# A change to a kernel

A Trainium2 kernel in raw Bass. Each change is traced through the code before it is run; then its result is given, and at the end why.

## The inputs

The reference program's inputs, by name, type and shape:

~~~text
x: float32 [10000, 512]
src: int32 [20000]
dst: int32 [20000]
L0_gnn_Wl0: float32 [512, 512]
L0_gnn_bl0: float32 [512]
L0_gnn_Wr0: float32 [512, 512]
L0_gnn_a0: float32 [512]
L0_gnn_Wl1: float32 [512, 512]
L0_gnn_bl1: float32 [512]
L0_gnn_Wr1: float32 [512, 512]
L0_gnn_a1: float32 [512]
L0_gnn_Wl2: float32 [512, 512]
L0_gnn_bl2: float32 [512]
L0_gnn_Wr2: float32 [512, 512]
L0_gnn_a2: float32 [512]
L0_ffn_Wr: float32 [512, 8]
L0_ffn_br: float32 [8]
L0_ffn_W1: float32 [8, 512, 64]
L0_ffn_b1: float32 [8, 64]
L0_ffn_W2: float32 [8, 64, 512]
L0_ffn_b2: float32 [8, 512]
~~~

## The kernel

This version passes the check below. Parts that the changes do not touch are left out, as marked.

~~~python
from contextlib import ExitStack
import concourse.bass as bass
from concourse import mybir
ALU = mybir.AluOpType
ACT = mybir.ActivationFunctionType
AX = mybir.AxisListType
F32 = mybir.dt.float32
F32R = mybir.dt.float32r
BF16 = mybir.dt.bfloat16
I32 = mybir.dt.int32
U32 = mybir.dt.uint32
# ... lines 12 to 17 stand in the diff
    N, D = x.shape
    E = src.shape[0]
    X = W1.shape[0]
    F = W1.shape[2]
    C = D // P
    LAYERS = len(Wl)
    NT = -(-N // P)
    ET = -(-E // P)
    ER = E - (ET - 1) * P
    NR = N - (NT - 1) * P
    PAIRS = NT // 2
    assert D == 512 and X * F == 512 and X == 8 and NT == 2 * PAIRS + 1 and ET == 4 * PAIRS + 1
    EB = ET - P
    ZERO = ET * P
    BLOCKS = [(0, P), (1, EB)]
    def uses(slot):
# ... lines 34 to 39 stand in the diff
        def pb(name, shape, dt=F32):
            return ctx.enter_context(nc.psum_tensor(name, shape, dt))
        def sem(name):
            return ctx.enter_context(nc.semaphore(name))
        def sems(name, n):
            return [sem(f"{name}{k}") for k in range(n)]
# ... lines 46 to 61 stand in the diff
        lists = sb("lists", [P, 2 * ET])
        nodeI = sb("nodeI", [P, NT], I32)
        rdeg = sb("rdeg", [P, NT])
        small = sb("small", [P, 15])
        ixe, ixn, ixf = (small[:, k:k + n].bitcast(I32) for k, n in ((0, 4), (4, 2), (6, 4)))
        half, scrap = small[:, 10:11], small[0:1, 11:15]
        wgs = sb("wgs", [P, C, X])
        bgs = sb("bgs", [P, X])
        st = sb("st", [P, 2, 17])
        sm = sb("sm", [P, 2, 8 * X])
        LG, EX, TOP, CW, HIGH, LOW = (X * k for k in (0, 1, 2, 3, 4, 6))
        STAT, MEAN, VAR, RSTD, SHIFT, LOWEST, SUM, INV, IDX, TOPW = 0, 6, 7, 8, 9, 10, 11, 12, 13, 15
        op = sb("op", [P, 2, 8])
        LO, HI, DST, START, HEAD, BEGUN, NEXT, PREV = range(8)
        hTs0 = hTs[:, 0].rearrange("p c n -> p (c n)")
        hTs1 = hTs[:, 1].rearrange("p c n -> p (c n)")
# ... lines 78 to 84 stand in the diff
        onehot = hTs1.bitcast(BF16).rearrange("p (g n) -> p g n", g=4)
        mendM = hTs1[:, 0:2 * ET].rearrange("p (b t) -> p b t", b=2)
        openlo = [hTs1[:, 320:320 + P], outs[:, 3, 320:320 + P]]
        loT = outs[:, 3, 0:ET]
        hiT = outs[:, 3, ET:2 * ET]
        counts, colsum, starts, work = (outs[:, 2, 80 * k:80 * k + NT] for k in range(4))
        dstT = outs[:, 2, 320:320 + ET]
        def tmp(k, n=P):
            return res[:, NT - 8 + k // 4, (k % 4) * P:(k % 4) * P + n]
# ... lines 94 to 105 left out
        psT = [pb(f"psT{s}", [P, D]) for s in range(2)]
        psY = [pb(f"psY{s}", [P, D]) for s in range(2)]
        psS = [pb(f"psS{s}", [P, D]) for s in range(2)]
        psH = pb("psH", [P, D])
        psM = pb("psM", [P, D])
        ids_pad = sem("ids_pad")
        ids_in = sem("ids_in")
        const_set = sem("const_set")
# ... lines 114 to 119 stand in the diff
        lists_ps = sem("lists_ps")
        lists_set = sem("lists_set")
        plan_in = sem("plan_in")
        plan_ps = sem("plan_ps")
        plan_rp = sem("plan_rp")
        plan_hf = sem("plan_hf")
        plan_done = sem("plan_done")
        wy_in = sem("wy_in")
        wz_in = sem("wz_in")
        bvec_in = sem("bvec_in")
        avec_in = sem("avec_in")
# ... lines 131 to 134 left out
        vchain = sem("vchain")
        xn_ready = sems("xn_ready", 2)
        xT_ps = sems("xT_ps", 2)
        xT_sb = sems("xT_sb", 2)
        xT_kept = sems("xT_kept", 2)
        y_ps = sems("y_ps", 2)
        y_sb = sems("y_sb", 2)
# ... lines 142 to 148 left out
        edge_in = sems("edge_in", 4)
        hi_set = sems("hi_set", 4)
        lo_set = sems("lo_set", 4)
        sel_set = sems("sel_set", 4)
# ... lines 153 to 159 stand in the diff
        mend_g = sems("mend_g", 2)
        mend_ps = sem("mend_ps")
        mend_add = sem("mend_add")
        mend_st = sem("mend_st")
# ... lines 164 to 176 left out
        def all_turns(eng, signals, rounds, step=1):
            for slot, s in enumerate(signals):
                eng.wait_ge(s, rounds * uses(slot) * step)
        def turns(eng, n, fresh):
            if fresh:
                yield 0
            with eng.Fori(1 if fresh else 0, n) as i:
                yield i
        def each_pair(eng, step, fresh):
            for i in turns(eng, PAIRS, fresh):
# ... lines 187 to 192 stand in the diff
                    step(i, c)
            step(PAIRS, 0)
        def edge_blocks(eng):
# ... lines 196 to 202 stand in the diff
        START_SLOT = (1, 0)
        MEND_SLOT = (2, 3)
        def stored(eng, b, l):
            for g in range(4):
                n = P // 4 if b == 0 else uses(g)
                eng.wait_ge(seg_st[g], 16 * (l * uses(g) + n))
        def two_on(edges):
            return [(i, c + 2) for i, c in edges if not (isinstance(i, int) and 4 * i + c + 2 >= ET)]
        def rows_of(t, n=P):
# ... lines 212 to 217 stand in the diff
            t, s, n = at(i, c, 2)
            eng.wait_ge(read[s], rounds * uses(s) + n)
            r = NR if isinstance(t, int) and t == NT - 1 else P
            eng.dma_start(ring[0:r, s, :], x[rows_of(t, r)]).then_inc(signal[s], 16)
        @block.sync
        def _(sp):
            def load_w(buf, w, signal):
                sp.dma_start(buf[:, :, :], w.rearrange("(c p) n -> p c n", p=P)).then_inc(signal, 16)
            def load_row(buf, v, signal):
                sp.dma_start(buf[:, :], v.partition_broadcast(P)).then_inc(signal, 16)
            def store_y(i, c, k):
                t, s, n = at(i, c, 2)
                sp.wait_ge(y_sb[s], k * uses(s) + n + 1)
                sp.dma_start(y_d[rows_of(t)], outs[:, s, :]).then_inc(y_st[s], 16)
            sp.wait_ge(ids_pad, 2)
            for name, v in (("src", src), ("dst", dst)):
                sp.dma_start(int_rows(name, 0), v[0:P * P].rearrange("(t p) -> t p", p=P)).then_inc(ids_in, 16)
                sp.dma_start(int_rows(name, 1)[0:EB - 1], v[P * P:E - ER].rearrange("(t p) -> t p", p=P))\
                  .then_inc(ids_in, 16)
                sp.dma_start(int_rows(name, 1)[EB - 1:EB, 0:ER], v[E - ER:E].rearrange("(t p) -> t p", p=ER))\
                  .then_inc(ids_in, 16)
            load_w(wy, Wl[0], wy_in)
            for k in range(4):
                sp.dma_start(b2raw[k * X:(k + 1) * X, :], b2).then_inc(b2_in, 16)
            sp.wait_ge(zero_set, 1)
# ... lines 243 to 260 stand in the diff
                    stored(sp, b, l)
                    if b == 0:
                        sp.wait_ge(seg_ps[START_SLOT[b]], (l + 1) * uses(START_SLOT[b]))
                    sp.dma_start(rows[0:r, START_SLOT[b], :], starts_d[b * P:b * P + r]).then_inc(mend_in[b], 16)
# ... lines 265 to 270 stand in the diff
                if l + 1 == LAYERS:
                    sp.wait_ge(mend_st, 32 * LAYERS)
                    for c in range(2):
# ... lines 274 to 285 stand in the diff
                    load_w(wz, W2.rearrange("e f d -> (e f) d"), wz_in)
            def store_out(i, c, r=P):
                t, s, n = at(i, c, 2)
                sp.wait_ge(o_sb[s], n + 1)
                sp.dma_start(out[rows_of(t, r)], kept(t, r)).then_inc(o_st[s], 16)
            for c in (2, 3):
                load_x(sp, 0, c, outs, var_in, 1, xe_in)
            for i in turns(sp, PAIRS - 2, True):
                for c in range(2):
                    load_x(sp, i, c + 4, outs, var_in, 1, xe_in)
# ... lines 296 to 301 left out
            sp.wait_ge(zero_st, 16)
        @block.gpsimd
        def _(pool):
# ... lines 305 to 319 left out
            pool.memset(first[0:1, :], 1.0).then_inc(const_set, 1)
# ... lines 321 to 339 left out
            def gather_edge(i, c, l):
                t, g, n = at(i, c, 4)
                used = l * uses(g) + n
                pool.wait_ge(seg_ps[g], used)
                pool.tensor_copy(ixe[:, g:g + 1], col(srcT, t)).then_inc(ix_e[g], 1)
                pool.wait_ge(ix_e[g], used + 1)
                pool.indirect_dma_start(out=rows[:, g, :], out_offset=None, in_=y_d,
                                        in_offset=bass.IndirectOffsetOnAxis(ap=ixe[:, g:g + 1], axis=0),
                                        bounds_check=i + (NT * P - 1 + c)).then_inc(edge_in[g], 16)
            def gather_node(i, c, l, read=xn_ready):
                t, s, n = at(i, c, 2)
                used = l * uses(s) + n
                pool.wait_ge(read[s], (uses(s) if read is var_in else (l + 1) * uses(s)) + n)
                pool.tensor_copy(ixn[:, s:s + 1], col(nodeI, t)).then_inc(ix_n[s], 1)
                pool.wait_ge(ix_n[s], used + 1)
# ... lines 355 to 357 left out
            for l in range(LAYERS):
# ... lines 359 to 365 left out
                for b, r in BLOCKS:
                    stored(pool, b, l)
                    g = MEND_SLOT[b]
                    pool.wait_ge(seg_ps[g], (l + 1) * uses(g))
                    last = P * P - 1 if b == 0 else ZERO
                    pool.indirect_dma_start(out=rows[0:r, g, :], out_offset=None, in_=s_d[0:last + 1],
                                            in_offset=bass.IndirectOffsetOnAxis(ap=ixf[0:r, b:b + 1], axis=0),
                                            bounds_check=last).then_inc(mend_g[b], 16)
# ... lines 374 to 387 left out
            def scale_shift(i, c):
# ... lines 389 to 391 left out
                pool.tensor_tensor(st[:, s, SHIFT:SHIFT + 1], st[:, s, MEAN:MEAN + 1], st[:, s, RSTD:RSTD + 1],
                                   ALU.mult).then_inc(shift_in[s], 1)
# ... lines 394 to 402 left out
        def _(pe):
            def transposes(dest, tile, signal=None):
                for c in range(C):
                    mm = pe.transpose(dest[:, c * P:(c + 1) * P], tile[:, c * P:(c + 1) * P], ident[:, :])
                if signal is not None:
                    mm.then_inc(signal, 1)
            def product(dest, xT, w, signal=None, last=True):
                for c in range(C):
                    mm = pe.matmul(dest, xT[:, c, :], w[:, c, :], start=(c == 0), stop=(last and c == C - 1))
                if signal is not None:
                    mm.then_inc(signal, 1)
            def turn_lists():
                pe.wait_ge(rows_set, 1)
                for b, r in BLOCKS:
                    for k, name in enumerate(("src", "lo", "hi", "head")):
                        mm = pe.transpose(psS[b][:, k * P:k * P + r], flt_rows(name, b)[0:r, :], ident[0:r, 0:r])
                    mm.then_inc(lists_ps, 1)
            def x_transpose(i, c, k):
                t, s, n = at(i, c, 2)
# ... lines 422 to 465 stand in the diff
                pe.matmul(psM[:, P:P + NT], ones, counts, start=True, stop=True)
                pe.matmul(psM[:, 2 * P:2 * P + ET], first, dstT, start=True, stop=True)
                for b, r in BLOCKS:
                    mm = pe.transpose(psH[:, (1 + b) * P:(1 + b) * P + r], openlo[b][0:r, :], ident[0:r, 0:r])
                mm.then_inc(plan_ps, 1)
            def plan_heads():
                pe.wait_ge(plan_rp, 1)
                for b, r in BLOCKS:
                    mm = pe.matmul(psS[b][0:r, 0:NT], openlo[b][:, 0:r], starts, start=True, stop=True)
# ... lines 475 to 483 stand in the diff
                before = (g + 2) % 4
                pe.wait_ge(seg_sb[before], l * uses(before) + n + (g >= 2))
                pe.wait_ge(sel_set[g], used + 1)
                pe.wait_ge(hi_set[g], used + 1)
                pe.wait_ge(lo_set[g], used + 1)
                pe.matmul(psS[g % 2][:, :], sel[:, g, :], highs[:, g, :], start=True, stop=False)
                pe.matmul(psS[g % 2][:, :], sel[:, g, :], lows[:, g, :], start=False, stop=True)\
# ... lines 491 to 499 stand in the diff
                if l == 0:
                    plan_heads()
                for node, edges in edge_blocks(pe):
                    z_product(*node, l)
# ... lines 504 to 507 left out
                for b, r in BLOCKS:
                    for kb, kr in BLOCKS[b:]:
                        pe.wait_ge(mend_in[kb], 16 * (l + 1))
                        mm = pe.matmul(psS[b][0:r, :], mendM[0:kr, kb, b * P:b * P + r],
                                       rows[0:kr, START_SLOT[kb], :], start=(kb == b), stop=(kb == 1))
                    mm.then_inc(mend_ps, 1)
# ... lines 514 to 524 stand in the diff
                product(psM[:, 0:X], xTs[:, s], wgs, lg_ps[s])
            def up(i, c):
                t, s, n = at(i, c, 2)
                pe.wait_ge(hg_sb[s], n)
                product(psY[s][:, :], xTs[:, s], wy, y_ps[s])
            def hidden_turn(i, c, first=False):
                t, s, n = at(i, c, 2)
                _, so, no = at(i, c - 1, 2)
                pe.wait_ge(hg_sb[s], n + 1)
                if not first:
                    pe.wait_ge(hT_sb[so], no + 1)
                    pe.wait_ge(cw_sb[so], no + 1)
# ... lines 537 to 540 left out
            def down(i, c, first=False):
                t, s, n = at(i, c, 2)
                _, so, no = at(i, c - 1, 2)
                if not first:
                    pe.wait_ge(o_sb[so], no + 1)
                pe.wait_ge(hT_sb[s], n + 1)
                product(psH[:, :], hTs[:, s], wz, last=False)
                pe.wait_ge(cw_sb[s], n + 1)
                pe.matmul(psH[:, :], cwT[:, s, :], b2s[:, :], start=False, stop=True).then_inc(o_ps[s], 1)
            pe.wait_ge(small_in, 32)
            x_turn(0, 0)
            all_turns(pe, z_sb, LAYERS)
            router(0, 0, True)
            pe.wait_ge(wy_in, 16 * (LAYERS + X))
# ... lines 555 to 561 stand in the diff
                    x_turn(i, c + 1)
                    router(i, c)
                    hidden_turn(i, c - 1, start)
                    up(i, c)
# ... lines 566 to 575 left out
        def _(act):
            def copy(o, i_, signal):
                act.activation(o, i_, ACT.Copy).then_inc(signal, 1)
# ... lines 579 to 596 stand in the diff
                copy(highs[:, g, :], rows[:, g, :], hi_set[g])
            def take_sums(i, c, l):
                t, g, n = at(i, c, 4)
# ... lines 600 to 626 stand in the diff
                        take_sums(*e, l)
                    for e in two_on(edges)[2:]:
                        high(*e, l)
                for node, edges in edge_blocks(act):
                    block_of(node, edges)
            def take_xT(i, c):
                t, s, n = at(i, c, 2)
                act.wait_ge(xT_ps[s], LAYERS * uses(s) + n + 1)
                act.wait_ge(y_ps[s], LAYERS * uses(s) + n)
                copy(xTs[:, s].rearrange("p c n -> p (c n)"), psT[s][:, :], xT_sb[s])
# ... lines 637 to 642 left out
            def norm(i, c):
                t, s, n = at(i, c, 2)
                act.wait_ge(shift_in[s], n + 1)
                act.activation(rows[:, 2 + s, :], kept(t), ACT.Identity, scale=st[:, s, RSTD:RSTD + 1],
                               bias=st[:, s, SHIFT:SHIFT + 1]).then_inc(xn_ready[s], 1)
# ... lines 648 to 655 left out
            act.wait_ge(mend_ps, 2 * LAYERS)
# ... lines 657 to 675 left out
        def _(dve):
            done = [0]
            def link(ins):
                done[0] += 1
                ins.then_inc(vchain, 1)
                dve.wait_ge(vchain, done[0])
            def linker(tile, per):
                k = [0]
                base = done[0]
                def one(ins):
                    k[0] += 1
                    ins.then_inc(vchain, 1)
                    dve.wait_ge(vchain, tile * per + (base + k[0]))
                    assert k[0] <= per
                return one
            def copy(o, i_):
                return dve.tensor_copy(o, i_)
            def split_dst():
                dve.wait_ge(ids_in, 96)
                for b, r in BLOCKS:
                    dve.tensor_scalar(int_rows("lo", b)[0:r], int_rows("dst", b)[0:r], P - 1, None,
                                      ALU.bitwise_and).then_inc(vchain, 1)
                    dve.tensor_scalar(int_rows("hi", b)[0:r], int_rows("dst", b)[0:r], 7, None,
                                      ALU.arith_shift_right).then_inc(vchain, 1)
                    dve.tensor_copy(flt_rows("dst", b)[0:r], int_rows("dst", b)[0:r]).then_inc(vchain, 1)
                    dve.tensor_copy(flt_rows("src", b)[0:r], int_rows("src", b)[0:r]).then_inc(vchain, 1)
                done[0] += 8
                dve.wait_ge(vchain, done[0])
            def set_heads():
                dve.wait_ge(const_set, 10)
                for b, r in BLOCKS:
                    val, dstf = flt_rows("val", b), flt_rows("dst", b)
                    dve.tensor_copy(flt_rows("lo", b)[0:r], int_rows("lo", b)[0:r]).then_inc(vchain, 1)
                    dve.tensor_copy(flt_rows("hi", b)[0:r], int_rows("hi", b)[0:r]).then_inc(vchain, 1)
                    dve.memset(val[0:r, 0:1], 0.0).then_inc(vchain, 1)
                    dve.tensor_copy(op[0:r, b, DST:DST + 1], dstf[0:r, 0:1]).then_inc(vchain, 1)
                    dve.tensor_tensor(val[0:r, 1:P], dstf[0:r, 1:P], dstf[0:r, 0:P - 1], ALU.not_equal)\
                       .then_inc(vchain, 1)
                done[0] += 10
                dve.wait_ge(vchain, done[0])
                for b, r in BLOCKS:
                    val = flt_rows("val", b)
                    dve.tensor_copy(op[0:r, b, LO:LO + 1], flt_rows("lo", b)[0:r, 0:1]).then_inc(vchain, 1)
                    dve.tensor_copy(op[0:r, b, HI:HI + 1], flt_rows("hi", b)[0:r, 0:1]).then_inc(vchain, 1)
                    dve.tensor_tensor(val[0:r, 1:P], val[0:r, 1:P], iota[0:r, 1:P], ALU.mult).then_inc(vchain, 1)
                done[0] += 6
                dve.wait_ge(vchain, done[0])
# ... lines 723 to 726 left out
                dve.sem_inc(rows_set, 1)
            def take_lists():
                dve.wait_ge(lists_ps, 2)
                for b, r in BLOCKS:
                    for k, table in enumerate((srcT[:, :], loT, hiT, headT[:, :])):
                        dve.tensor_copy(table[:, b * P:b * P + r], psS[b][:, k * P:k * P + r]).then_inc(vchain, 1)
                done[0] += 8
                dve.wait_ge(vchain, done[0])
                dve.sem_inc(lists_set, 1)
            def split_b2():
# ... lines 737 to 743 left out
                dve.scalar_tensor_tensor(b2s[:, :], b2high, is_high, b2raw, ALU.mult, ALU.add).then_inc(b2_set, 1)
# ... lines 745 to 752 left out
            def variance(s):
                var = st[:, s, VAR:VAR + 1]
                dve.tensor_scalar(var, var, EPS, None, ALU.add).then_inc(var_in[s], 1)
# ... lines 756 to 759 left out
            def norm_x_end(i, c):
# ... lines 761 to 763 left out
                dve.tensor_scalar(rows[:, 2 + s, :], rows[:, s, :], st[:, s, MEAN:MEAN + 1],
                                  st[:, s, RSTD:RSTD + 1], ALU.subtract, ALU.mult).then_inc(xn_ready[s], 1)
            def one_hot(i, c):
                t, g, n = at(i, c, 4)
                dve.wait_ge(oh_used[g], n)
                dve.tensor_scalar(onehot[:, g, 0:P], iota[:, :], col(loT, t), None, ALU.is_equal)\
                   .then_inc(oh_set[g], 1)
                dve.tensor_scalar(onehot[:, g, P:P + NT], iota[:, 0:NT], col(hiT, t), None, ALU.is_equal)\
                   .then_inc(oh_set[g], 1)
# ... lines 773 to 778 stand in the diff
            take_lists()
            for c in range(4):
                one_hot(0, c)
            norm_x(0, 2, link)
            split_b2()
            done[0] -= 2 * 3
            with dve.Fori(1, PAIRS) as i:
# ... lines 786 to 793 left out
            def make_plan():
# ... lines 795 to 803 left out
                dve.sem_inc(plan_in, 1)
# ... lines 805 to 811 left out
                dve.sem_inc(plan_rp, 1)
# ... lines 813 to 830 left out
                dve.sem_inc(plan_done, 1)
            def take_z(i, c, l):
                t, s, n = at(i, c, 2)
                dve.wait_ge(z_ps[s], l * uses(s) + n + 1)
                dve.tensor_tensor(kept(t), psY[s][:, :], bvec[:, :], ALU.add).then_inc(z_sb[s], 1)
            def select(i, c, l):
                t, g, n = at(i, c, 4)
                dve.wait_ge(seg_ps[g], l * uses(g) + n)
                dve.tensor_scalar(sel[:, g, :], iota[:, :], col(headT, t), None, ALU.is_equal)\
                   .then_inc(sel_set[g], 1)
            def low(i, c, l):
                t, g, n = at(i, c, 4)
                dve.wait_ge(hi_set[g], l * uses(g) + n + 1)
                dve.tensor_tensor(lows[:, g, :], rows[:, g, :], highs[:, g, :].bitcast(F32), ALU.subtract)\
# ... lines 845 to 886 stand in the diff
                ta, _, na = at(i, c + 2, 2)
                a, v, q = rows[:, s, :], rows[:, 2 + s, :], outs[:, s, :]
                def stat(k, size=1):
                    return st[:, s, k:k + size]
                def gate(k, size=X):
                    return sm[:, s, k:k + size]
                if own:
                    dve.wait_ge(lg_ps[s], n + 1)
                    k_lg = step(dve.scalar_tensor_tensor(gate(LG), psM[:, 0:X], -1.0, bgs[:, :],
                                                         ALU.mult, ALU.subtract))
                if ahead:
                    dve.wait_ge(node_in[s], 16 * ((LAYERS - 1) * uses(s) + na + 1))
                    k_a = step(dve.scalar_tensor_tensor(a, a, col(rdeg, ta), kept(ta), ALU.mult, ALU.add))
                if own:
                    after(k_lg)
                    dve.tensor_reduce(stat(LOWEST), gate(LG), AX.X, ALU.min).then_inc(lg_sb[s], 1)
                if ahead:
                    after(k_a)
                    dve.wait_ge(xT_ps[s], LAYERS * uses(s) + na)
# ... lines 906 to 941 left out
                if own:
# ... lines 943 to 946 left out
                    dve.wait_ge(y_ps[s], LAYERS * uses(s) + n + 1)
# ... lines 948 to 955 left out
                    dve.scalar_tensor_tensor(h3, h3, 0.0, gate(CW).unsqueeze(2).to_broadcast([P, X, F]),
                                             ALU.max, ALU.mult).then_inc(hg_sb[s], 1)
                    after(k_high)
                    dve.tensor_tensor(low, twice, high, ALU.subtract).then_inc(cw_set[s], 1)
            def finish(i, c):
                t, s, n = at(i, c, 2)
                dve.wait_ge(o_ps[s], n + 1)
                dve.tensor_tensor(kept(t), psH[:, :], kept(t), ALU.add).then_inc(o_sb[s], 1)
            def numbered(turn, per, base):
                made = [0]
                def step(ins):
                    made[0] += 1
                    assert made[0] <= per
                    ins.then_inc(vchain, 1)
                    return made[0]
                def after(k):
                    dve.wait_ge(vchain, turn * per + (base + k))
# ... lines 973 to 977 left out
            dve.wait_ge(bvec_in, 16 * (LAYERS + 1))
# ... lines 979 to 1009 left out
~~~

## The check

Each version is built for the chip and then run in the instruction-level simulator with its race detector on. The run must end, and the outputs must be finite and agree with the reference within bounds. A version can fail by a data race, a semaphore race, a deadlock, NaN or inf, wrong values, a read of memory that it has not written, or a refusal by the build. The simulator fills memory that was never written with NaN and refuses most reads of bytes that still belong to an earlier tile. The race detector takes semaphore waits and drains, with what follows from them, as order. Queue order serves between TensorE's matmuls and transposes, except in the row-tile case below; on another engine it does not order a compute instruction's write after an earlier compute instruction's read, whatever the distance. It also counts as data races, when nothing orders them, two engines on one PSUM bank and 32-partition quadrant, reads included; two matmuls from different row tiles of one tiling mode into one bank and quadrant; and two Pool instructions in which different Q7 cores both read or both write the same 16 partitions, the cores being counted from each operand's start partition. A wait on an engine's compute instruction covers its earlier compute instructions. Most reads of SBUF or PSUM bytes last written under another tensor's name are refused, padding included.

## Change 1, to the kernel above

~~~diff
--- before.py
+++ after.py
@@ -12,6 +12,8 @@
 P = 128
 EPS = 1e-5
 FAR = 1 << 22
+STEP = 2.0 ** 12
+UNDER = 1.0 - 2.0 ** -13
 def at(i, c, ring):
     return i * ring + c, c % ring, i + c // ring
 def build(nc, x, src, dst, Wl, bl, Wr, al, Wg, bg, W1, b1, W2, b2, out):
@@ -34,6 +36,7 @@
         return PAIRS + (slot == 0)
     y_d = nc.dram_tensor("y_rows", (NT * P, D), F32, kind="Internal").ap()
     s_d = nc.dram_tensor("sum_rows", (ET * P + 1, D), F32, kind="Internal").ap()
+    b2_d = nc.dram_tensor("b2_rows", (4 * X, D), F32, kind="Internal").ap()
     with ExitStack() as ctx:
         def sb(name, shape, dt=F32):
             return ctx.enter_context(nc.sbuf_tensor(name, shape, dt))
@@ -46,16 +49,19 @@
         res = sb("res", [P, NT, D])
         wy_at = nc.sbuf_base
         wy = sb("wy", [P, C, D])
+        wz_at = nc.sbuf_base
         wz = sb("wz", [P, C, D])
         rows_at = nc.sbuf_base
         rows = sb("rows", [P, 4, D])
+        outs_at = nc.sbuf_base
         outs = sb("outs", [P, 4, D])
-        xTs = sb("xTs", [P, 2, C, P])
+        hw_at = nc.sbuf_base
+        hw = sb("hw", [P, C, D])
         hTs_at = nc.sbuf_base
         hTs = sb("hTs", [P, 2, C, P])
+        bvec_at = nc.sbuf_base
         bvec = sb("bvec", [P, D])
-        avec = sb("avec", [P, D])
-        b2s = sb("b2s", [4 * X, D], F32R)
+        acol = sb("acol", [P, 2, C])
         ident = sb("ident", [P, P])
         iota = sb("iota", [P, P])
         lists_at = nc.sbuf_base
@@ -78,7 +84,16 @@
         srcT = lists[:, 0:ET].bitcast(I32)
         headT = lists[:, ET:2 * ET]
         cwT = nc.alloc_sbuf_tensor_at("cwT", [4 * X, 2, P], F32R, offset=lists_at)
-        highs = nc.alloc_sbuf_tensor_at("highs", [P, 4, D], F32R, offset=wy_at)
+        highs = nc.alloc_sbuf_tensor_at("highs", [P, 4, D], F32R, offset=hw_at)
+        xTs = nc.alloc_sbuf_tensor_at("xTs", [P, 2, C, P], F32, offset=hw_at)
+        b2s = nc.alloc_sbuf_tensor_at("b2s", [4 * X, D], F32R, offset=hw_at + 8 * D)
+        avec = nc.alloc_sbuf_tensor_at("avec", [P, D], F32, offset=hw_at + 12 * D)
+        w_high = nc.alloc_sbuf_tensor_at("w_high", [P, C, D], F32R, offset=wy_at)
+        w_low = nc.alloc_sbuf_tensor_at("w_low", [P, C, D], F32R, offset=wz_at)
+        w_cross = nc.alloc_sbuf_tensor_at("w_cross", [P, C, D], F32R, offset=hw_at)
+        x_high = nc.alloc_sbuf_tensor_at("x_high", [P, D], F32R, offset=hTs_at)
+        x_low = nc.alloc_sbuf_tensor_at("x_low", [P, D], F32R, offset=bvec_at)
+        x_cross = nc.alloc_sbuf_tensor_at("x_cross", [P, 2, D], F32R, offset=outs_at + 8 * D)
         lows = nc.alloc_sbuf_tensor_at("lows", [P, 4, D], F32R, offset=rows_at)
         sel = nc.alloc_sbuf_tensor_at("sel", [P, 4, P], F32R, offset=hTs_at)
         lower, ones, first = (hTs[:, 0, k, :] for k in range(3))
@@ -114,6 +129,19 @@
         small_in = sem("small_in")
         b2_in = sem("b2_in")
         b2_set = sem("b2_set")
+        b2_st = sem("b2_st")
+        b2_back = sem("b2_back")
+        acol_in = sem("acol_in")
+        parts_set = sem("parts_set")
+        xh_set = sem("xh_set")
+        xl_set = sem("xl_set")
+        xd_set = sems("xd_set", 2)
+        hh_ps = sem("hh_ps")
+        ll_ps = sem("ll_ps")
+        neg_ps = sems("neg_ps", 2)
+        neg_set = sems("neg_set", 2)
+        acol_set = sem("acol_set")
+        wide = sems("wide", 2)
         zero_set = sem("zero_set")
         zero_st = sem("zero_st")
         rows_set = sem("rows_set")
@@ -153,7 +181,6 @@
         seg_ps = sems("seg_ps", 4)
         seg_sb = sems("seg_sb", 4)
         seg_st = sems("seg_st", 4)
-        xT_back = sems("xT_back", 2)
         z_ps = sems("z_ps", 2)
         z_sb = sems("z_sb", 2)
         mend_in = sems("mend_in", 2)
@@ -187,6 +214,20 @@
                 for c in range(2):
                     step(i, c)
             step(PAIRS, 0)
+        def span(eng, first, last):
+            if eng is nc.tensor:
+                yield from range(first, last)
+            else:
+                with eng.Fori(first, last) as i:
+                    yield i
+        def each_split(eng, step):
+            for c in range(2):
+                step(0, c)
+            for i in span(eng, 1, PAIRS - 1):
+                for c in range(2):
+                    step(i, c)
+            for t in range(NT - 3, NT):
+                step(t // 2, t % 2)
         def each_four(eng, step, fresh):
             for i in turns(eng, PAIRS, fresh):
                 for c in range(4):
@@ -196,7 +237,7 @@
             yield (0, 1), [(0, 0), (0, 1)]
             yield (1, 0), [(0, 2), (0, 3)]
             yield (1, 1), [(1, 0), (1, 1)]
-            with eng.Fori(2, PAIRS) as i:
+            for i in span(eng, 2, PAIRS):
                 yield (i, 0), [(i, -2), (i, -1)]
                 yield (i, 1), [(i, 0), (i, 1)]
             yield (PAIRS, 0), [(PAIRS - 1, 2), (PAIRS - 1, 3), (PAIRS, 0)]
@@ -212,6 +253,10 @@
             return slice(t * P, t * P + n) if isinstance(t, int) else bass.ds(t * P, n)
         def kept(t, n=P):
             return res[0:n, t, :] if isinstance(t, int) else res[0:n, bass.ds(t, 1), :].rearrange("p a d -> p (a d)")
+        def part(t, c):
+            if isinstance(t, int):
+                return res[:, t, c * P:(c + 1) * P]
+            return res[:, bass.ds(t, 1), c * P:(c + 1) * P].rearrange("p a n -> p (a n)")
         def col(table, t):
             return table[:, t:t + 1] if isinstance(t, int) else table[:, bass.ds(t, 1)]
         def load_x(eng, i, c, ring, read, rounds, signal):
@@ -243,18 +288,19 @@
             sp.dma_start(s_d[ZERO:ZERO + 1], zeros[0:1, :]).then_inc(zero_st, 16)
             load_w(wz, Wr[0], wz_in)
             load_row(bvec, bl[0], bvec_in)
-            load_row(avec, al[0], avec_in)
             load_row(bgs, bg, small_in)
+            with nc.allow_non_contiguous_dma(reason="one slope a partition"):
+                for l in range(LAYERS - 1):
+                    sp.dma_start(acol[:, l, :], al[l].rearrange("(c p) -> p c", p=P)).then_inc(acol_in, 16)
             sp.dma_start(wgs[:, :, :], Wg.rearrange("(c p) n -> p c n", p=P)).then_inc(small_in, 16)
             each_pair(sp, lambda i, c: store_y(i, c, 0), True)
+            sp.wait_ge(b2_set, 1)
+            sp.dma_start(b2_d, b2s[:, :].bitcast(F32)).then_inc(b2_st, 16)
             def store_seg(i, c, l):
                 t, g, n = at(i, c, 4)
                 sp.wait_ge(seg_sb[g], l * uses(g) + n + 1)
                 sp.dma_start(s_d[rows_of(t)], outs[:, g, :]).then_inc(seg_st[g], 16)
             for l in range(LAYERS):
-                if l > 0:
-                    all_turns(sp, xn_ready, l + 1)
-                    load_row(avec, al[l], avec_in)
                 each_four(sp, lambda i, c: store_seg(i, c, l), l == 0)
                 starts_d = s_d[0:ET * P].rearrange("(t p) d -> t p d", p=P)[:, 0, :]
                 for b, r in BLOCKS:
@@ -265,6 +311,11 @@
                 if l + 1 < LAYERS:
                     load_w(wy, Wl[l + 1], wy_in)
                 else:
+                    for g in range(4):
+                        sp.wait_ge(seg_ps[g], LAYERS * uses(g))
+                    load_row(avec, al[l], avec_in)
+                    sp.wait_ge(b2_st, 16)
+                    sp.dma_start(b2s[:, :].bitcast(F32), b2_d).then_inc(b2_back, 16)
                     for e in range(X):
                         sp.dma_start(wy[:, :, e * F:(e + 1) * F], W1[e].rearrange("(c p) f -> p c f", p=P))\
                           .then_inc(wy_in, 16)
@@ -274,12 +325,14 @@
                         load_x(sp, 0, c, outs, var_in, 1, xe_in)
                 all_turns(sp, z_sb, l + 1)
                 if l + 1 < LAYERS:
-                    for i in turns(sp, PAIRS, True):
+                    for i in turns(sp, PAIRS - 1, True):
                         for c in range(2):
                             store_y(i, c, l + 1)
-                        if isinstance(i, int):
-                            load_w(wz, Wr[l + 1], wz_in)
-                            load_row(bvec, bl[l + 1], bvec_in)
+                    sp.wait_ge(ll_ps, (l + 1) * NT)
+                    load_w(wz, Wr[l + 1], wz_in)
+                    load_row(bvec, bl[l + 1], bvec_in)
+                    store_y(PAIRS - 1, 0, l + 1)
+                    store_y(PAIRS - 1, 1, l + 1)
                     store_y(PAIRS, 0, l + 1)
                 else:
                     load_row(bvec, b1.rearrange("e f -> (e f)"), bvec_in)
@@ -422,44 +475,80 @@
                 pe.wait_ge(xn_ready[s], k * uses(s) + n + 1)
                 pe.wait_ge(xT_kept[s], k * uses(s) + n)
                 transposes(psT[s], rows[:, 2 + s, :], xT_ps[s])
+            def kept_product(dest, t, w, signal):
+                for c in range(C):
+                    mm = pe.matmul(dest, part(t, c), w[:, c, :], start=(c == 0), stop=(c == C - 1))
+                mm.then_inc(signal, 1)
             def y_product(i, c, k):
                 t, s, n = at(i, c, 2)
-                pe.wait_ge(xT_sb[s], k * uses(s) + n + 1)
+                pe.wait_ge(xT_kept[s], k * uses(s) + n + 1)
                 pe.wait_ge(y_sb[s], k * uses(s) + n)
-                product(psY[s][:, :], xTs[:, s], wy, y_ps[s])
+                kept_product(psY[s][:, :], t, wy, y_ps[s])
+            def y_high(i, c, k):
+                t, s, n = at(i, c, 2)
+                pe.wait_ge(xh_set, (k - 1) * NT + t + 1)
+                pe.wait_ge(y_sb[s], k * uses(s) + n)
+                for q in range(C):
+                    mm = pe.matmul(psY[s][:, :], x_high[:, q * P:(q + 1) * P], w_high[:, q, :],
+                                   start=(q == 0), stop=False, skip_group_check=True)
+                mm.then_inc(hh_ps, 1)
+            def y_low(i, c, k):
+                t, s, n = at(i, c, 2)
+                pe.wait_ge(xl_set, (k - 1) * NT + t + 1)
+                for q in range(C):
+                    mm = pe.matmul(psY[s][:, :], x_low[:, q * P:(q + 1) * P], w_low[:, q, :],
+                                   start=False, stop=(q == C - 1), skip_group_check=True)
+                mm.then_inc(ll_ps, 1)
+            def y_cross(i, c, k):
+                t, s, n = at(i, c, 2)
+                pe.wait_ge(xd_set[s], (k - 1) * uses(s) + n + 1)
+                pe.wait_ge(wide[s], (k - 1) * uses(s) + n + 1)
+                for q in range(C):
+                    mm = pe.matmul(psY[s][:, :], x_cross[:, s, q * P:(q + 1) * P], w_cross[:, q, :],
+                                   start=False, stop=(q == C - 1), skip_group_check=True)
+                mm.then_inc(y_ps[s], 1)
             def count(i, c, start=False):
                 t, g, n = at(i, c, 4)
                 pe.wait_ge(oh_set[g], 2 * (n + 1))
                 pe.matmul(psH[:, 0:NT], onehot[:, g, 0:P], onehot[:, g, P:P + NT], start=start, stop=True,
                           skip_group_check=True).then_inc(oh_used[g], 1)
+            def first_dense():
+                x_transpose(0, 0, 0)
+                turn_lists()
+                pe.wait_ge(wy_in, 16)
+                y_product(0, 0, 0)
+                count(0, 0, True)
+                count(0, 1)
+                count(0, 2)
+                x_transpose(0, 1, 0)
+                y_product(0, 1, 0)
+                x_transpose(0, 2, 0)
+                count(0, 3)
+                count(0, 4)
+                for i in range(1, PAIRS):
+                    for c in range(2):
+                        x_transpose(i, c + 1, 0)
+                        y_product(i, c, 0)
+                        count(i, 2 * c + 1)
+                        count(i, 2 * c + 2)
+                y_product(PAIRS, 0, 0)
             def dense(k):
                 x_transpose(0, 0, k)
-                if k == 0:
-                    turn_lists()
-                else:
-                    all_turns(pe, z_sb, k)
-                pe.wait_ge(wy_in, 16 * (k + 1))
-                y_product(0, 0, k)
-                if k == 0:
-                    count(0, 0, True)
-                    count(0, 1)
-                    count(0, 2)
+                all_turns(pe, z_sb, k)
                 x_transpose(0, 1, k)
-                if k > 0:
-                    x_transpose(0, 2, k)
-                y_product(0, 1, k)
-                if k == 0:
-                    x_transpose(0, 2, k)
-                    count(0, 3)
-                    count(0, 4)
-                with pe.Fori(1, PAIRS) as i:
-                    for c in range(2):
-                        x_transpose(i, c + 1, k)
-                        y_product(i, c, k)
-                        if k == 0:
-                            count(i, 2 * c + 1)
-                            count(i, 2 * c + 2)
-                y_product(PAIRS, 0, k)
+                pe.wait_ge(parts_set, k)
+                def tile(i, c):
+                    first = isinstance(i, int) and i + c == 0
+                    last = isinstance(i, int) and 2 * i + c + 1 == NT
+                    if not (isinstance(i, int) and 2 * i + c + 2 >= NT):
+                        x_transpose(i, c + 2, k)
+                    y_high(i, c, k)
+                    if not (first or last):
+                        y_cross(i, c - 1, k)
+                    y_low(i, c, k)
+                each_split(pe, tile)
+                y_cross(PAIRS - 1, 1, k)
+                y_cross(PAIRS, 0, k)
             def plan_counts():
                 pe.wait_ge(plan_in, 1)
                 pe.matmul(psM[:, 0:NT], lower, counts, start=True, stop=True)
@@ -475,9 +564,8 @@
                 mm.then_inc(plan_hf, 1)
             def z_product(i, c, l):
                 t, s, n = at(i, c, 2)
-                pe.wait_ge(xT_back[s], l * uses(s) + n + 1)
                 pe.wait_ge(z_sb[s], l * uses(s) + n)
-                product(psY[s][:, :], xTs[:, s], wz, z_ps[s])
+                kept_product(psY[s][:, :], t, wz, z_ps[s])
             def segment_sum(i, c, l):
                 t, g, n = at(i, c, 4)
                 used = l * uses(g) + n
@@ -491,9 +579,11 @@
                   .then_inc(seg_ps[g], 1)
             pe.wait_ge(const_set, 10)
             for l in range(LAYERS):
-                dense(l)
                 if l == 0:
+                    first_dense()
                     plan_counts()
+                else:
+                    dense(l)
                 all_turns(pe, y_sb, l + 1)
                 pe.wait_ge(wz_in, 16 * (l + 1))
                 z_product(0, 0, l)
@@ -514,11 +604,11 @@
             def x_turn(i, c):
                 t, s, n = at(i, c, 2)
                 pe.wait_ge(xn_ready[s], LAYERS * uses(s) + n + 1)
-                pe.wait_ge(xT_sb[s], LAYERS * uses(s) + n)
+                pe.wait_ge(xT_sb[s], n)
                 transposes(psT[s], rows[:, 2 + s, :], xT_ps[s])
             def router(i, c, first=False):
                 t, s, n = at(i, c, 2)
-                pe.wait_ge(xT_sb[s], LAYERS * uses(s) + n + 1)
+                pe.wait_ge(xT_sb[s], n + 1)
                 _, so, no = at(i, c - 1, 2)
                 if not first:
                     pe.wait_ge(lg_sb[so], no + 1)
@@ -555,7 +645,7 @@
             up(0, 0)
             x_turn(0, 1)
             pe.wait_ge(wz_in, 16 * (LAYERS + 1))
-            pe.wait_ge(b2_set, 1)
+            pe.wait_ge(b2_back, 16)
             for i in turns(pe, PAIRS - 1, True):
                 for c in (1, 2):
                     start = isinstance(i, int) and c == 1
@@ -579,18 +669,24 @@
             def keep_xT(i, c, k):
                 t, s, n = at(i, c, 2)
                 act.wait_ge(xT_ps[s], k * uses(s) + n + 1)
-                act.wait_ge(y_ps[s], k * uses(s) + n)
-                copy(xTs[:, s].rearrange("p c n -> p (c n)"), psT[s][:, :], xT_sb[s])
-                copy(kept(t), psT[s][:, :], xT_kept[s])
+                if k == 0:
+                    copy(kept(t), psT[s][:, :], xT_kept[s])
+                    return
+                act.activation(psS[s][:, :], psT[s][:, :], ACT.Relu, scale=-1.0).then_inc(neg_ps[s], 1)
+                act.wait_ge(neg_ps[s], (k - 1) * uses(s) + n + 1)
+                for q in range(C):
+                    x_ = act.activation(part(t, q), psS[s][:, q * P:(q + 1) * P], ACT.Copy,
+                                        scale=acol[:, k - 1, q:q + 1])
+                x_.then_inc(neg_set[s], 1)
+            def widen(i, c, k):
+                t, s, n = at(i, c, 2)
+                act.wait_ge(ll_ps, (k - 1) * NT + t + 1)
+                act.activation(psY[s][:, :], psY[s][:, :], ACT.Copy, scale=1.0 + 1.0 / STEP).then_inc(wide[s], 1)
             def take_y(i, c, k):
                 t, s, n = at(i, c, 2)
                 act.wait_ge(y_ps[s], k * uses(s) + n + 1)
                 act.wait_ge(y_st[s], 16 * (k * uses(s) + n))
                 copy(outs[:, s, :], psY[s][:, :], y_sb[s])
-            def give_xT(i, c, l):
-                t, s, n = at(i, c, 2)
-                act.wait_ge(z_ps[s], l * uses(s) + n)
-                copy(xTs[:, s].rearrange("p c n -> p (c n)"), kept(t), xT_back[s])
             def high(i, c, l):
                 t, g, n = at(i, c, 4)
                 act.wait_ge(edge_in[g], 16 * (l * uses(g) + n + 1))
@@ -600,27 +696,40 @@
                 act.wait_ge(seg_ps[g], l * uses(g) + n + 1)
                 act.wait_ge(seg_st[g], 16 * (l * uses(g) + n))
                 copy(outs[:, g, :], psS[g % 2][:, :], seg_sb[g])
+            act.wait_ge(acol_set, 1)
             for l in range(LAYERS):
                 if l > 0:
                     for g in range(4):
                         act.wait_ge(seg_st[g], 16 * l * uses(g))
                     all_turns(act, z_ps, l)
                 keep_xT(0, 0, l)
-                for i in turns(act, PAIRS, l == 0):
-                    for c in range(2):
-                        keep_xT(i, c + 1, l)
-                        take_y(i, c, l)
-                take_y(PAIRS, 0, l)
-                all_turns(act, xT_kept, l + 1)
-                give_xT(0, 0, l)
-                give_xT(0, 1, l)
+                if l == 0:
+                    for i in turns(act, PAIRS, True):
+                        for c in range(2):
+                            keep_xT(i, c + 1, 0)
+                            take_y(i, c, 0)
+                else:
+                    keep_xT(0, 1, l)
+                    def tile(i, c):
+                        first = isinstance(i, int) and i + c == 0
+                        if not first:
+                            widen(i, c - 1, l)
+                        if not (isinstance(i, int) and 2 * i + c + 2 >= NT):
+                            keep_xT(i, c + 2, l)
+                        if isinstance(i, int) and 2 * i + c + 1 == NT:
+                            widen(i, c, l)
+                        if not first:
+                            take_y(i, c - 1, l)
+                    each_split(act, tile)
+                    take_y(PAIRS, 0, l)
+                if l == 0:
+                    take_y(PAIRS, 0, l)
+                    act.wait_ge(b2_st, 16)
+                all_turns(act, y_ps, l + 1)
                 all_turns(act, y_st, l + 1, 16)
                 high(0, 0, l)
                 high(0, 1, l)
                 def block_of(node, edges):
-                    i, c = node
-                    if not (isinstance(i, int) and i == PAIRS):
-                        give_xT(i, c + 1, l)
                     for e in two_on(edges)[:2]:
                         high(*e, l)
                     for e in edges:
@@ -773,6 +882,8 @@
             norm_x(0, 0, link)
             split_dst()
             norm_x_end(0, 0)
+            dve.wait_ge(acol_in, 16 * (LAYERS - 1))
+            dve.tensor_scalar(acol[:, :, :], acol[:, :, :], -1.0, None, ALU.mult).then_inc(acol_set, 1)
             set_heads()
             norm_x(0, 1, link)
             norm_x_end(0, 1)
@@ -845,42 +956,87 @@
                    .then_inc(lo_set[g], 1)
             def next_x(i, c, k):
                 t, s, n = at(i, c, 2)
-                one = linker(t, 2)
                 dve.wait_ge(node_in[s], 16 * ((k - 1) * uses(s) + n + 1))
                 dve.wait_ge(xT_ps[s], k * uses(s) + n)
-                a, v = rows[:, s, :], rows[:, 2 + s, :]
-                one(dve.scalar_tensor_tensor(a, a, col(rdeg, t), kept(t), ALU.mult, ALU.add))
-                one(dve.scalar_tensor_tensor(v, a, 0.0, avec[:, :], ALU.min, ALU.mult))
-                dve.scalar_tensor_tensor(v, a, 0.0, v, ALU.max, ALU.add).then_inc(xn_ready[s], 1)
+                dve.scalar_tensor_tensor(rows[:, 2 + s, :], rows[:, s, :], col(rdeg, t), kept(t), ALU.mult, ALU.add)\
+                   .then_inc(xn_ready[s], 1)
+            def bend(i, c, k):
+                t, s, n = at(i, c, 2)
+                dve.wait_ge(neg_set[s], (k - 1) * uses(s) + n + 1)
+                dve.scalar_tensor_tensor(kept(t), psT[s][:, :], 0.0, kept(t), ALU.max, ALU.add).then_inc(xT_kept[s], 1)
+            def split_x(i, c, k):
+                t, s, n = at(i, c, 2)
+                used = (k - 1) * NT + t
+                dve.wait_ge(xT_kept[s], k * uses(s) + n + 1)
+                dve.wait_ge(hh_ps, used)
+                dve.tensor_scalar(x_high[:, :], kept(t), UNDER, None, ALU.mult).then_inc(xh_set, 1)
+                if not (isinstance(i, int) and 2 * i + c + 2 >= NT):
+                    next_x(i, c + 2, k)
+                if not (isinstance(i, int) and 2 * i + c + 1 >= NT):
+                    bend(i, c + 1, k)
+                dve.wait_ge(xh_set, used + 1)
+                dve.wait_ge(ll_ps, used)
+                _, so, no = at(i, c - 1, 2)
+                dve.wait_ge(xd_set[so], (k - 1) * uses(so) + no + 1)
+                dve.tensor_tensor(x_low[:, :], kept(t), x_high[:, :].bitcast(F32), ALU.subtract).then_inc(xl_set, 1)
+                dve.wait_ge(xl_set, used + 1)
+                dve.wait_ge(y_ps[s], k * uses(s) + n)
+                dve.scalar_tensor_tensor(x_cross[:, s, :], x_low[:, :].bitcast(F32), -(1.0 + STEP), kept(t),
+                                         ALU.mult, ALU.add)\
+                   .then_inc(xd_set[s], 1)
+            def split_w(l):
+                all_turns(dve, z_ps, l + 1)
+                for g in range(4):
+                    dve.wait_ge(seg_ps[g], (l + 1) * uses(g))
+                dve.wait_ge(wy_in, 16 * (l + 2))
+                def each_row(ins):
+                    for q in range(C):
+                        ins(q).then_inc(vchain, 1)
+                    done[0] += C
+                    dve.wait_ge(vchain, done[0])
+                def row(buf, q):
+                    return buf[:, q, :].bitcast(F32)
+                each_row(lambda q: dve.tensor_scalar(w_cross[:, q, :], wy[:, q, :], UNDER, None, ALU.mult))
+                each_row(lambda q: dve.tensor_tensor(w_low[:, q, :], wy[:, q, :], row(w_cross, q), ALU.subtract))
+                each_row(lambda q: dve.tensor_tensor(w_high[:, q, :], wy[:, q, :], row(w_low, q), ALU.subtract))
+                each_row(lambda q: dve.scalar_tensor_tensor(w_cross[:, q, :], row(w_cross, q), -1.0 / STEP,
+                                                            row(w_low, q), ALU.mult, ALU.add))
+                each_row(lambda q: dve.tensor_scalar(w_low[:, q, :], row(w_low, q), STEP, None, ALU.mult))
+                dve.sem_inc(parts_set, 1)
             for l in range(LAYERS):
                 if l == 0:
                     make_plan()
                 dve.wait_ge(bvec_in, 16 * (l + 1))
-                def part(e):
+                def take_edge(e):
                     select(*e, l)
                     low(*e, l)
                 def block_of(node, edges):
                     for e in two_on(edges)[:2]:
-                        part(e)
+                        take_edge(e)
                     take_z(*node, l)
                     for e in two_on(edges)[2:]:
-                        part(e)
+                        take_edge(e)
                 take_z(0, 0, l)
-                part((0, 0))
-                part((0, 1))
+                take_edge((0, 0))
+                take_edge((0, 1))
                 for node, edges in edge_blocks(dve):
                     block_of(node, edges)
+                if l + 1 < LAYERS:
+                    split_w(l)
                 for b, r in BLOCKS:
                     g = MEND_SLOT[b]
                     dve.wait_ge(mend_g[b], 16 * (l + 1))
                     dve.wait_ge(mend_ps, 2 * l + b + 1)
                     dve.tensor_tensor(rows[0:r, g, :], rows[0:r, g, :], psS[b][0:r, :], ALU.add)\
                        .then_inc(mend_add, 1)
-                dve.wait_ge(avec_in, 16 * (l + 1))
                 all_turns(dve, z_sb, l + 1)
                 if l + 1 < LAYERS:
-                    each_pair(dve, lambda i, c: next_x(i, c, l + 1), False)
-                    done[0] += 2 * NT
+                    next_x(0, 0, l + 1)
+                    next_x(0, 1, l + 1)
+                    bend(0, 0, l + 1)
+                    each_split(dve, lambda i, c: split_x(i, c, l + 1))
+                else:
+                    dve.wait_ge(avec_in, 16)
             def experts(i, c, steps, ahead=True, own=True):
                 step, after = steps
                 t, s, n = at(i, c, 2)
~~~

### Trace

1. Hunks in order.
- Constants STEP and UNDER are added.
- DRAM b2_d is added.
- SBUF: hw (8192 bytes a partition) replaces the own space of xTs, avec and b2s, and acol is new.
- Aliases: highs, xTs, b2s, avec and w_cross lie on hw; w_high on wy; w_low on wz; x_high on hTs; x_low on bvec; x_cross on outs slots 2 and 3.
- New semaphores include hh_ps, ll_ps, xd_set and wide; xT_back goes.
- span, each_split and part are helpers.
- SP: acol loads, a b2s round trip through b2_d, avec only in the last layer, and wz and bvec loads gated by ll_ps.
- PE: kept_product reads res; y_high, y_low and y_cross use psY; dense is re-ordered.
- The expert waits on xT_sb lose LAYERS, and b2_back replaces b2_set.
- ACT: keep_xT via psS, widen on psY, give_xT removed.
- DVE: the acol negation, next_x shortened, bend, split_x, split_w.

2. hw aliases. With D = 512, xTs fills bytes 0 to 8D, b2s 8D to 12D, avec 12D to 16D, so these three are disjoint. highs and w_cross cover everything. Could highs overwrite b2s before it is saved? SP issues the b2_d store after b2_set, and ACT has `act.wait_ge(b2_st, 16)` ahead of the first high. The restore comes after seg_ps of all four slots at LAYERS uses and after b2_st, under the name b2s; PE waits `b2_back, 16`. avec is loaded at the same point and awaited by `avec_in, 16`. These are ordered.

3. split_w(l). It waits for all z_ps (wz consumed), all seg_ps (highs consumed; segment_sum waits lo_set, which also covers DVE's reads of highs) and wy_in 16*(l+2): at l = 0 that is 32, the first load plus Wl[1]. SP issues that load after the stores of segments, none of which needs split_w, so no cycle. Each of the five groups waits on vchain before the next, so w_high overwrites wy row by row only after rows were read, and each read finds bytes written under its own name. parts_set reaches l+1, which PE awaits as k. Closed.

4. keep_xT for k > 0. ACT writes psS[s], waits neg_ps, then writes four parts of res; neg_set follows the last. Could the next Relu overwrite psS[s] under those reads? It waits xT_ps[s], whose transposes wait xT_kept[s], which bend raises after neg_set. The chain holds. acol values arrive through acol_in 16*(LAYERS-1), are negated, and ACT waits acol_set.

5. psY and widen. y_high starts the group, y_low adds, ACT rescales in place after `ll_ps >= (k-1)*NT + t + 1`, and y_cross waits wide[s]. Between them PE touches only the other slot's bank. The Trainium skill's PSUM page says VectorE and ScalarE writes leave the has_written bits alone, so y_cross adds onto the scaled data. The three psY accesses are sequenced.

6. Liveness by hand, tile t. PE: transpose t+2, high t, cross t-1, low t. DVE: x_high t (hh of t-1), next_x t+2, bend t+1, x_low t (ll of t-1, xd of t-1), x_cross t (y_sb of t-2). ACT: widen t-1, keep t+2, take_y t-1. Tile 0: widen and cross are skipped. Middle tile 4: high needs y_sb of tile 2, which take_y raises in ACT's tile 3 after PE's cross 2 in PE's tile 3. Last tile NT-1: PE runs high, low, then cross NT-2 and cross NT-1; ACT widens NT-2, then NT-1, then takes NT-2. take_y NT-2 needs y_st of NT-4, which SP's loop up to PAIRS-2 stores. No cycle appears.

7. x_high on hTs. The first write follows seg_ps (sel consumed, via split_w); later writes wait hh_ps, and DVE's own x_low read is covered by xl_set waits. x_cross on outs slots 2 and 3: the old segment rows are in DRAM, since ACT waits seg_st before keep_xT, and split_x waits xT_kept which follows neg_set. For reuse, y_sb of t-2 follows y_ps of t-2, so its y_cross is over. Both close.

8. x_low on bvec. It has two readers: PE in y_low, and DVE in
`dve.scalar_tensor_tensor(x_cross[:, s, :], x_low[:, :].bitcast(F32), ...)`.
Within the loop the overwriter waits both: `ll_ps, used` and `xd_set[so]`. Does SP, which overwrites the same bytes, wait for both as well? SP has
`sp.wait_ge(ll_ps, (l + 1) * NT)` and then `load_w(wz, ...)`, `load_row(bvec, bl[l + 1], bvec_in)`.
The wz load is safe, for w_low's late reader is only y_low.

9. The bvec load for l = 0, k = 1, tile NT-1 = (PAIRS, 0), slot 0. DVE raises xl_set to NT with the x_low write. Then PE's y_low, gated by `xl_set >= NT`, may run at once, and its last matmul brings ll_ps to NT. DVE meanwhile waits xl_set and y_sb[0] and only then runs the x_cross instruction. PE's y_cross of that tile, the one that waits xd_set, is issued after y_low, so ll_ps = NT says nothing of it. The preceding cross in PE order is that of NT-3 (the last tile skips its cross).

10. Does another wait of SP cover it? Before ll_ps SP has stored tiles up to (PAIRS-2, 1), that is NT-4, via y_sb; those precede the last x_cross. store_y(PAIRS-1, ...) and store_y(PAIRS, 0), which would follow xd_set of the last tile, come after the load in SP's order. A wait on the xl_set instruction covers DVE's earlier instructions, not the later x_cross. So the DMA write of bvec and DVE's read of x_low for tile NT-1 have no order between them in either direction. In time, the load may land later than the read, but a detector that takes waits as order does not accept that; if the load were early, the read would also meet bytes under the name bvec.

11. Other places, briefly. bvec's earlier readers, take_z of layer l, are DVE instructions ahead of x_low; z_sb is awaited through all_turns before next_x. The expert phase reads xTs under its own name after take_xT; its xT_sb counts from 0 since keep_xT no longer raises it. Omitted expert lines cannot be judged, nor can the full space total; the replaced buffers shrink the sum.

12. Weighing. The arithmetic split and the waits inside the loops hold up as printed. The one unordered pair is the bvec load against the last x_cross read of x_low, present in every layer step with l+1 < LAYERS and on every schedule as an ordering gap. The forecast is a data race report.

Verdict before the run: it fails with a data race (chance of passing: 8 in 100).

### Result

The version failed with a data race.

~~~text
RaceCondition: Single-core race (core 0)
WRITE(bvec) without proper synchronization with prior op READ(x_low_58) which is DVE instruction #1673, but this WRITE is only synchronized with DVE instructions through #1672. The current op is SDMA packets on HWDGE queue of SP (qSPDynamicHW) engines 0,1,2,3,4,5,6,7,8,9,10,11,12,13,14,15 (#335 on engine 0).
Prior Instruction I-11779 : DVE TensorScalarPtr wait:S[y_ps0]>=79 out=[dt.float32r@x_cross_59_set:[[1024, 128], [1, 512]]] in=[dt.float32@x_low_58_set:[[512, 128], [1, 512]], -4097, dt.float32@res_set+39936:[[40448, 128], [1, 512]]] op0=AluOpType.mult reverse0=False op1=AluOpType.add reverse1=False apply_transpose=False is_tensor_scalar_addr=False is_scalar_tensor_tensor=True is_tensor_tensor_scan=False negate_second_output=False  update:S[xd_set0]++1
Current Instruction I-232 :  SP DMACopy out=[dt.float32@bvec_set:[[512, 128], [1, 512]]] in=[dt.float32@in_L0_gnn_bl1_set:[[0, 128], [1, 512]]] queue=qSPDynamicHW mode=Copy oob_is_err=True cce_op=AluOpType.bypass single_packet=False ant_dge_precooked=True  update:S[bvec_in]+=16
~~~

## Trying a fix

Step 9 found it: `res_set+39936` is tile 39936/512 = 78, the last, so NT = 79. The prior wait is `y_ps0>=79`, not `y_sb[0]`. DVE #1673 reads `x_low_58` and raises `xd_set0`; SP's `bvec` load, ordered only through #1672, must await it.

~~~diff
--- before.py
+++ after.py
@@ -331,4 +331,5 @@
                     sp.wait_ge(ll_ps, (l + 1) * NT)
                     load_w(wz, Wr[l + 1], wz_in)
+                    all_turns(sp, xd_set, l + 1)
                     load_row(bvec, bl[l + 1], bvec_in)
                     store_y(PAIRS - 1, 0, l + 1)
~~~

The wait covers every x_cross read, and `ll_ps` still covers PE's reads. Step l + 1 raises each `xd_set[s]` to (l + 1) * uses(s), so the count is reachable. The last x_cross needs y_ps of NT-3, and ACT's take_y there needs only stores up to NT-5, already issued, so no cycle forms. Later increments follow the bvec load. The main risk is another alias race or wrong values hidden behind this stop. Chance of passing: 82 in 100.

The patched version passed the check.

The run passes (the patched version was not run on a chip), and with it the missing order is supplied: the patch cures the fault. The slot 1 half of `all_turns(sp, xd_set, l + 1)` adds no order, since the last tile's `x_low` already follows `xd_set[so]`. The patch also holds the stores behind the `bvec` load until the last `x_cross`; the `wz` load keeps its place. The printed lines show no other place to mend.

## Why change 1 failed

The rule comes from the check's statement: a DMA write must be ordered after every earlier engine read of the same bytes, by semaphore waits or drains and what follows from them. Before the change `bvec` had its own bytes, read by `take_z`, and `all_turns(sp, z_sb, l + 1)` covered those reads ahead of the refill. With `x_low` placed at `offset=bvec_at`, that wait no longer reaches the last reader.

The hazard is real on a chip, since nothing in the failing version orders that DMA write after that DVE read. Whether a run on a chip would meet it depends on timing (not run).

The trace in hindsight. The forecast before the first run was right. Step 9 decided it, with step 10 ruling out other waits.

The wait that the try corrects in step 9 is also misread in steps 6 and 7, as "y_sb of t-2"; the printed line is `dve.wait_ge(y_ps[s], k * uses(s) + n)`. Step 7's reuse of `x_cross` still closes, directly on `y_ps`.

False in step 10: "store_y(PAIRS-1, ...) and store_y(PAIRS, 0), which would follow xd_set of the last tile". Only tile 78's store does; tiles 76 and 77 finish `y_cross` without it.

The tile counts hold: the SP loop ends at tile 75, NT-4. The pass of the patched version settles the liveness and alias closures for the check. Step 11 rested in part on left-out lines, and its "the replaced buffers shrink the sum" is false: `xTs`, `avec` and `b2s` took 4096 + 2048 + 2048 = 8192 bytes a partition, `hw` takes the same 8192, and `acol` adds 2 × 4 × 4 = 32, so the sum grows slightly.

To carry over. When a buffer is aliased onto another that a DMA refills, list every reader on every engine, and check that the refill waits for each one's completion, directly or through other waits; a matmul's counter does not cover a vector read issued after the instruction that fed it, unless a wait ahead of that matmul counted the read.
